# A change to a kernel

A Trainium2 kernel in raw Bass. Each change is traced through the code before it is run; then its result is given, and at the end why.

## The inputs

From the reference program:

~~~python
kernel_name = 'mk_xattn_seq_d4_seqx_r8_4ece1c'
~~~

The reference program's inputs, by name, type and shape:

~~~text
x: float32 [4, 256, 160]
ctx_768: float32 [4, 512, 96]
L0_xattn_Wq: float32 [160, 160]
L0_xattn_Wk: float32 [96, 160]
L0_xattn_Wv: float32 [96, 160]
L0_xattn_Wo: float32 [160, 160]
L0_xattn_bo: float32 [160]
L1_xattn_n1_g: float32 [160]
L1_xattn_n1_b: float32 [160]
L1_xattn_q1: float32 [160, 160]
L1_xattn_k1: float32 [160, 160]
L1_xattn_v1: float32 [160, 160]
L1_xattn_o1_w: float32 [160, 160]
L1_xattn_o1_b: float32 [160]
L1_xattn_n2_g: float32 [160]
L1_xattn_n2_b: float32 [160]
L1_xattn_q2: float32 [160, 160]
L1_xattn_k2: float32 [96, 160]
L1_xattn_v2: float32 [96, 160]
L1_xattn_o2_w: float32 [160, 160]
L1_xattn_o2_b: float32 [160]
L1_xattn_n3_g: float32 [160]
L1_xattn_n3_b: float32 [160]
L1_xattn_ff_w1: float32 [160, 1280]
L1_xattn_ff_b1: float32 [1280]
L1_xattn_ff_w2: float32 [640, 160]
L1_xattn_ff_b2: float32 [160]
L2_xattn_Wq: float32 [160, 160]
L2_xattn_Wk: float32 [96, 160]
L2_xattn_Wv: float32 [96, 160]
L2_xattn_Wq_ca: float32 [4, 160]
L2_xattn_Wk_ca: float32 [96, 160]
L2_xattn_Wv_ca: float32 [96, 160]
L2_xattn_Wout: float32 [160, 160]
L2_xattn_b_out: float32 [160]
L3_xattn_n1_g: float32 [160]
L3_xattn_n1_b: float32 [160]
L3_xattn_q1: float32 [160, 160]
L3_xattn_k1: float32 [160, 160]
L3_xattn_v1: float32 [160, 160]
L3_xattn_o1_w: float32 [160, 160]
L3_xattn_o1_b: float32 [160]
L3_xattn_n2_g: float32 [160]
L3_xattn_n2_b: float32 [160]
L3_xattn_q2: float32 [160, 160]
L3_xattn_k2: float32 [96, 160]
L3_xattn_v2: float32 [96, 160]
L3_xattn_o2_w: float32 [160, 160]
L3_xattn_o2_b: float32 [160]
L3_xattn_n3_g: float32 [160]
L3_xattn_n3_b: float32 [160]
L3_xattn_ff_w1: float32 [160, 1280]
L3_xattn_ff_b1: float32 [1280]
L3_xattn_ff_w2: float32 [640, 160]
L3_xattn_ff_b2: float32 [160]
~~~

## The kernel

This version passes the check below. Parts that the changes do not touch are left out, as marked.

~~~python
from contextlib import ExitStack
import numpy as np
import concourse.bass as bass
from concourse import mybir
F32 = mybir.dt.float32
FR = mybir.dt.float32r
ALU = mybir.AluOpType
ACT = mybir.ActivationFunctionType
AX = mybir.AxisListType
B, SQ, D = 4, 256, 160
SK, C = 512, 96
P = 128
TQ = SQ // P
DH = D // 2
FF = 4 * D
FC = FF // P
NCA = 4
NENC = SK - NCA
EPS = 1e-5
ATT = {
    0: dict(kind="cross", H=20, dh=8, sr=32, nq=SQ, nk=SK, hps=2, hpm=1),
    1: dict(kind="self", H=20, dh=8, sr=32, nq=SQ, nk=SQ, hps=2, hpm=2),
# ... lines 23 to 28 left out
PHASES = [(0,), (1,), (2,), (4, 3), (5,), (6,)]
WARM_UP = 4
LAST_WARM = 4
LAST_FEED = ("ff3", B - 1)
N_CONST = 8
N_ST = 2
N_SP = 3
N_MX = 2
N_P = 8
RING = 4
RUN = 1
PV_LAG = 2
FIRST_W = 3
K_LEAD = 4
TAIL = 40
BG_LEAD = 11
M_LEAD = 8
W_MAIN = {"q0": (0, 160), "o0": (160, 320), "q3": (320, 480), "o3": (480, 640)}
W_BLOCK = {"qkv": (0, 480), "o1": (480, 640), "q2": (640, 800), "o2": (800, 960), "w1": (960, 2240)}
W_CTX = {0: (0, 320), 3: (320, 640), "ca": (640, 960)}
BIAS = {0: 0, 1: 1, 2: 2, "ff1": 3, 3: 4, 5: 5, 6: 6, "ff3": 7}
LNS = {1: 0, 2: 1, "ff1": 2, 5: 3, 6: 4, "ff3": 5}
PHASE = {u: ph for ph, us in enumerate(PHASES) for u in us}
def instance(u, b):
    return B * PHASE[u] + b
def chunk_rows(nk, c):
    return min(P, nk - P * c)
def of(u):
    return P // ATT[u]["sr"]
def half(u, h):
    return h % of(u) // (of(u) // 2)
def same_half(u, qd):
    hs = range(4 * qd, 4 * qd + 4)
    return [[h for h in hs if half(u, h) == k] for k in range(2)]
def runs(u):
    n_c = -(-ATT[u]["nk"] // P)
    return [list(range(c, min(c + RUN, n_c))) for c in range(0, n_c, RUN)]
def items_of(u, qd):
    a, tiles = ATT[u], q_tiles(u)
    per = [[(t, rows, hs[i:i + a["hpm"]]) for i in range(0, 2, a["hpm"]) for t, rows in tiles] for hs in same_half(u, qd)]
    return [item for both in zip(per[1], per[0]) for item in both]
def q_tiles(u):
    return [(t, P) for t in range(TQ)] if ATT[u]["nq"] == SQ else [(TQ, ATT[u]["nq"])]
def merge(one, other):
    out, j = [], 0
    for i, s in enumerate(one):
        out.append(s)
        while j < (i + 1) * len(other) // len(one):
            out.append(other[j])
            j += 1
    return out + other[j:]
def ctx_keys(u, b):
    s = []
    for pair in range(2):
        s += [("kv_proj", u, b, t) for t in (2 * pair, 2 * pair + 1)]
        s += [("k_tr", u, b, pair, gg) for gg in range(3 if ATT[u]["sr"] == 32 else 2)]
    return s
def queries(u, b):
    return [("q_proj", u, b)] + [("q_tr", u, b, gg) for gg in range(3 if ATT[u]["sr"] == 32 else 2)]
def normed(tag, b):
    return [("ln", tag, b), ("norm", tag, b), ("h_tr", tag, b)]
def before(ph, b):
    if ph == 0:
        return [[("ctx_tr", b)] + ctx_keys(0, b), [("h_tr", 0, b)] + queries(0, b)]
    if ph in (1, 4):
        u = PHASES[ph][0]
        return [normed(u, b) + [("qkv_proj", u, b, t) for t in range(TQ)] + [("k_tr", u, b, 0, gg) for gg in range(3)]
                + [("q_tr", u, b, gg) for gg in range(3)]]
    if ph == 3:
        return [[("ca_q", b), ("q_tr", 4, b, 0)] + ctx_keys(3, b) + [("ca_kv", b), ("x_keys", b), ("k_tr", 4, b, 0, 0), ("k_tr", 4, b, 0, 1)],
                [("h_tr", 3, b)] + queries(3, b)]
    u = PHASES[ph][0]
    return [normed(u, b) + queries(u, b), ctx_keys(u, b)]
def behind(ph, b):
    def output(u):
        return [("x_bias", u, b)] + [("o_nat", u, b, i) for i in range(3)] + [("o_tr", u, b), ("o_proj", u, b)]
    def feed(tag):
        first = [("ln", tag, b), ("x_bias", tag, b), ("norm", tag, b), ("h_tr", tag, b)]
        if (tag, b) == LAST_FEED:
            return first + [(kind, tag, b, i) for i in range(3) for kind in ("ff_g", "ff_a")] + [("ff_o", tag, b)]
        return (first + [("ff_g", tag, b, i) for i in range(3)] + [("gelu", tag, b)]
                + [("ff_a", tag, b, i) for i in range(3)] + [("ff_o", tag, b)])
# ... lines 111 to 114 left out
def last_rows(b):
    return [("o_nat", 4, b, 0), ("c_tr", b), ("c_q", b), ("c_s", b), ("c_norm", b), ("c_p", b)]
def plan():
    quads, slots, span = [], [], []
# ... lines 119 to 133 left out
    def put(s, rank, step):
        due[step] = (s, rank, len(due))
    for q in quads:
        n, s0 = q["n"], q["start"]
        w = FIRST_W if q["first"] else len(quads[n - 1]["slots"])
        hi = s0 - M_LEAD
        lo = hi - w
        m = len(q["items"])
        if ATT[q["u"]]["sr"] == 32:
            put(lo - K_LEAD, 0, ("kdma", n))
        for i in range(m):
            put(lo + (i * w) // m, 1, ("max", n, i))
        put(hi, 2, ("negm", n))
# ... lines 147 to 154 left out
    def spread(lo, hi, steps):
        for i, step in enumerate(steps):
            put(lo + i * max(hi - lo, 1) / len(steps), 4, step)
    for k in range(len(PHASES) * B):
        ph, b = divmod(k, B)
        lists = before(ph, b)
        spread(span[k - 1][0] - lead if k else -80, span[k][0] - lead, spread_lists(lists))
        first = [("k_tr", 0, 0, 1, 2), ("q_tr", 0, 0, 2)] if k == 1 else []
        stages[k % 2].append((first, lists))
        last = {u: [q["n"] for q in quads if q["b"] == b and q["u"] == u][-1] for u in PHASES[ph]}
        until = span[k + 1][1] if k + 1 < len(span) else total + TAIL
# ... lines 166 to 172 left out
    order = simulate(quads, slots, due, stages)
    return order, quads, slots
def takes_buffer(step):
    kind = step[0]
    if kind in ("kv_proj", "qkv_proj", "k_tr", "x_keys"):
        u, b = (4, step[1]) if kind == "x_keys" else step[1:3]
        last = kind == "k_tr" and step[4] == (1 if ATT[u]["sr"] == 64 else 2)
        return "ks", (u, b, step[3] // 2 if kind == "kv_proj" else step[3] if kind == "k_tr" else 0), last
    if kind in ("ff_g", "gelu", "ff_a", "ff_o"):
        return None if step[1:3] == LAST_FEED else ("gate", step[2], kind == "ff_o")
    if kind == "ca_q" or kind == "q_tr" and step[1] == 4:
        return "qs_ca", step[1] if kind == "ca_q" else step[2], kind == "q_tr"
    if kind in ("q_proj", "q_tr") and step[1] == 3:
        return "qs_enc", step[2], kind == "q_tr" and step[3] == 1
    if kind in ("c_tr", "c_q", "c_s", "c_norm", "c_p", "c_o") or kind == "o_nat" and step[1] == 4:
        return "c", step[2 if kind == "o_nat" else 1], kind == "c_o"
    return None
def ring_places(quads):
    own = [q["n"] for q in quads if ATT[q["u"]]["sr"] == 32]
    return {n: (i % RING, i // RING, own[i - RING] if i >= RING else None) for i, n in enumerate(own)}
def spread_lists(lists):
    return merge(*lists) if len(lists) == 2 else lists[0]
def cost(step, quads):
    kind = step[0]
    act = lambda *ns: [("act", sum(60 + 0.834 * n for n in ns))]
    dve = lambda *ns: [("dve", sum(60 + 1.05 * n for n in ns))]
    f32 = lambda n: 1.67 * n
    if kind in ("kdma", "max", "negm", "mtr", "pv", "oev", "st"):
        q = [q for q in quads if step[1] in q["slots"]][0] if kind == "st" else quads[step[1]]
        u = q["u"]
        a = ATT[u]
        nq, nk, groups = a["nq"], a["nk"], 4 * a["sr"] // P
    elif kind in ("kv_proj", "k_tr", "q_tr", "q_proj", "qkv_proj", "o_nat") and len(step) > 2:
        a = ATT[step[1]]
        n_g = a["H"] * a["sr"] // P
    if kind == "kdma":
        return 0, [("dma", 2600)]
    if kind == "low":
        return 0, dve(*{"kv_proj": [160], "qkv_proj": [160, 160], "q_proj": [320], "ca_q": [160]}[step[1][0]])
    if kind == "max":
        rows = a["hpm"] * nk
        return 4 + 0.45 * rows, [("dve", 60 + 1.05 * rows)]
    if kind == "negm":
        return 0, [("dve", 280)]
    if kind == "mtr":
        return TR * groups * len(q_tiles(u)), dve(groups * nq)
    if kind == "st":
        return 236, act(a["hps"] * a["nq"])
    if kind == "pv":
        return len(runs(u)[step[2]]) * nq * 1.57, []
    if kind == "oev":
        return 0, act(nq)
    if kind in ("k_tr", "q_tr"):
        if step[1] == 4 and kind == "q_tr":
            return 4 * TR, act(4 * C)
        n = min(2, n_g - 2 * step[-1])
        return 2 * n * TR, act(n * SQ)
    if kind == "o_nat":
        n = len(parts_of(step[1], step[3]))
        return n * TR, dve(4 * n, 32 * n, LINK)
    if kind in ("ff_g", "ff_a"):
        n = min(2, FC - 2 * step[3])
        return n * f32(2 * SQ), (act if kind == "ff_g" else dve)(*n * [SQ])
    return {
        "ctx_tr": (4 * TR, act(32, 512)), "kv_proj": (f32(320), act(320, 160)),
        "q_proj": (f32(640), act(640)), "qkv_proj": (f32(960), act(320, 320, 160)),
        "h_tr": (4 * TR, act(256, 256)), "o_tr": (4 * TR, act(256, 256)),
        "o_proj": (f32(640), dve(320)), "ln": (0, [("dve", 760), ("pool", 910)]), "norm": (0, dve(200, 200)),
        "x_bias": (0, [("pool", 821)]), "x_keys": (0, act(640, 320) + dve(320)),
        "gelu": (0, [("act", 3700)]), "ff_o": (f32(10 * D), dve(320)), "ca_q": (f32(160), act(320)),
        "ca_kv": (350, dve(32, 32, 160)), "c_tr": (2 * TR, act(96, 96)), "c_q": (f32(4 * 96), act(96, 96)),
        "c_s": (f32(64), dve(32, 32) + act(32)), "c_norm": (0, dve(32, 8, 32)), "c_p": (f32(256), act(256)), "c_o": (f32(512), dve(256, 256)),
        "store": (0, []),
    }[kind]
LINK = 60
TR = 109
HANDOFF = 210
MODE = 95
DMA_LATENCY = 2000
def read_out(q):
    if q["qd"] or q["b"] < 2 and PHASE[q["u"]] == 0:
        return []
    ph, b = divmod(instance(q["u"], q["b"]) - 2, B)
    if q["u"] == 4:
        return [("o_nat", 4, b, 0)] if ph == 3 else []
    u = PHASES[ph][-1]
    return [("o_nat", u, b, 0 if u == 3 else 2)]
def simulate(quads, slots, due, stages):
    streams = [[("st", s) for s in range(len(slots))], [], [], []]
    places = ring_places(quads)
    for q in quads:
        n = q["n"]
        streams[1] += [("kdma", n)] * (n in places) + [("max", n, i) for i in range(len(q["items"]))] + [("negm", n)]
        streams[2].append(("mtr", n))
        streams[3] += [("pv", n, i) for i in range(len(runs(q["u"])))] + [("oev", n)]
    last_of, last_quad = {}, {}
    for q in quads:
        last_quad[instance(q["u"], q["b"])] = q
    for step in due:
        if step[0] in ("k_tr", "q_tr"):
# ... lines 273 to 279 left out
    def free(step, k):
        if k < 0:
            return []
        q = last_quad[k]
        if step[0] == "k_tr" and ATT[q["u"]]["sr"] == 32:
            return [("max", q["n"], len(q["items"]) - 1)]
        return [("oev", q["n"])]
    def needs(step):
        if step[0] == "q_tr" and step[1] == 4:
            return data_needs(step) + ([("oev", max(q["n"] for q in quads if q["u"] == 4 and q["b"] == step[2] - 2))] if step[2] >= 2 else [])
        return data_needs(step) + (free(step, instance(4 if step[0] == "x_keys" else step[1], step[1 if step[0] == "x_keys" else 2])
                                        - (2 if step[0] == "k_tr" else 3))
                                   if step[0] in ("kv_proj", "qkv_proj", "x_keys", "k_tr", "q_tr") else [])
    def data_needs(step):
        kind = step[0]
# ... lines 295 to 297 left out
            return [last_of["k_tr", q["u"], q["b"]]] + ([("st", quads[before]["slots"][-1])] if before is not None else [])
        if kind == "max":
            q = quads[step[1]]
            return [last_of["q_tr", q["u"], q["b"]], ("kdma", q["n"]) if q["n"] in places else last_of["k_tr", q["u"], q["b"]]]
        if kind == "negm":
            return [("max", step[1], len(quads[step[1]]["items"]) - 1)] + ([("mtr", step[1] - 1)] if step[1] else [])
        if kind == "mtr":
# ... lines 305 to 322 left out
        if kind in ("q_proj", "qkv_proj"):
# ... lines 324 to 331 left out
        if kind in ("ln", "x_bias"):
# ... lines 333 to 337 left out
        if kind in ("ff_g", "ff_a"):
# ... lines 339 to 353 left out
    def lane(step):
        if step[0] == "st":
            return half(slots[step[1]]["u"], slots[step[1]]["heads"][0])
        if step[0] == "max":
            return half(quads[step[1]]["u"], quads[step[1]]["items"][step[2]][2][0])
        return None
    def shape(step):
        return "rows" if step[0] in ("st", "max") else "columns" if step[0] == "pv" else "full"
    def pe_free(step):
        if shape(step) != mode:
            return max(lanes) + MODE
        return max(clock["pe"], max(lanes) if mode != "rows" else lanes[lane(step)])
    done, order, uses, maxes = {}, [], [], []
# ... lines 367 to 394 left out
        key, start, li, step = best
# ... lines 396 to 400 left out
        pe, after = cost(step, quads)
# ... lines 402 to 412 left out
        if step[0] in LOW:
            uses.append(("low", step))
            active_low.append([("low", step)])
        elif step[0] in SPARE:
# ... lines 417 to 420 left out
SPARE = {"ctx_tr", "kv_proj", "k_tr", "q_proj", "q_tr", "qkv_proj", "o_nat", "o_tr", "o_proj", "h_tr", "ff_g", "ff_a",
         "ff_o", "ca_q", "ca_kv", "c_tr", "c_q", "c_s", "c_p", "c_o", "mtr"}
LOW = {"kv_proj", "qkv_proj", "q_proj", "ca_q"}
SIGNALS = {
# ... lines 425 to 429 left out
ROWS_FROM = {1: ("o_proj", 0), 2: ("o_proj", 1), "ff1": ("o_proj", 2), 3: ("ff_o", "ff1"), 5: ("o_proj", 3),
             6: ("o_proj", 5), "ff3": ("o_proj", 6)}
def parts_of(u, i):
    if u == 4:
        return [(qd, 0, C) for qd in range(2)]
    if u == 3:
        return [(qd, t, P) for t in range(TQ) for qd in range(2)]
    return [(qd, i, P) for qd in range(4)] if i < 2 else [(4, t, P) for t in range(TQ)]
def build(nc, io):
    order, quads, slots = plan()
    value, seen, turn, uses = {}, {}, {}, 0
    for step in order:
# ... lines 442 to 448 left out
        if step[0] in SPARE:
            turn[step] = (uses % N_SP, uses // N_SP)
            uses += 1
    def slot_value(name, s):
        return value[name, ("st", s)]
    with ExitStack() as ctx:
        def sb(name, shape, dt=F32):
            return ctx.enter_context(nc.sbuf_tensor(name, shape, dt))
        def sem(name):
            return ctx.enter_context(nc.semaphore(name))
        st_ps = [ctx.enter_context(nc.psum_tensor(f"st_ps{i}", [P, 512], F32)) for i in range(N_ST)]
        mx_ps = [ctx.enter_context(nc.psum_tensor(f"mx_ps{i}", [P, 512], F32)) for i in range(N_MX)]
        pv_ps = ctx.enter_context(nc.psum_tensor("pv_ps", [P, 512], F32))
        sp_ps = [ctx.enter_context(nc.psum_tensor(f"sp_ps{i}", [P, 512], F32)) for i in range(N_SP)]
# ... lines 463 to 477 left out
        def two(name, shape, dt=F32):
            return B // 2 * [sb(f"{name}{i}", shape, dt) for i in range(2)]
        def three(name, shape, dt=F32):
            return [sb(f"{name}{i}", shape, dt) for i in range(3)]
# ... lines 482 to 488 left out
        hT_out = sb("hT_out", [P, 2, SQ])
        ctxT = [sb(f"ctxT{b}", [P, SK]) for b in range(B)]
        caT8 = [sb(f"caT8{b}", [C, 32]) for b in range(B)]
        kdense = two("kdense", [P, 5, SK], FR)
        kca = two("kca", [P, 2, SQ], FR)
        v20 = three("v20", [P, 4, 20, 9])
        v8 = three("v8", [P, 6, 8, 21])
        qs20 = two("qs20", [P, TQ, 20, 32], FR)
# ... lines 497 to 501 left out
        oTc = two("oTc", [P, 2, C])
        kbd = two("kbd", [DH, 2, 32])
        vbd = two("vbd", [32, D])
        ks20 = sb("ks20", [P, 2, 20, 32], FR)
        ks8 = sb("ks8", [P, 2, 8, 64], FR)
        mn20 = sb("mn20", [P, TQ, P], FR)
        mn8 = sb("mn8", [P, TQ, 2, P], FR)
        ring = sb("ring", [P, RING, 2, SK], FR)
        probs = sb("probs", [P, N_P, 512])
        gate = sb("gate", [P, FC, SQ])
        stats = [sb(f"stats{i}", [P, TQ, 6]) for i in range(3)]
# ... lines 513 to 524 left out
        S = {name: sem(name) for name in SIGNALS}
        spare_full = [sem(f"spare_full{i}") for i in range(N_SP)]
        spare_taken = [sem(f"spare_taken{i}") for i in range(N_SP)]
        ring_in = [sem(f"ring_in{i}") for i in range(RING)]
        s_in = [sem(f"inputs_in{b}") for b in range(B)]
        s_x = [sem(f"rows_in{b}") for b in range(B)]
        s_ident, s_wc = sem("ident_in"), sem("context_weights_in")
# ... lines 532 to 535 left out
        act_link = sem("act_link")
        pool_link = sem("pool_link")
        s_out = sem("stored")
        s_w, s_wq = sem("weights_in"), sem("first_query_weights_in")
        s_identr = sem("rounded_identity_ready")
        s_warm = sem("warm_up_source_ready")
        s_zero = sem("ring_and_sums_ready")
        s_keys, s_query = sem("key_stacks_ready"), sem("query_stacks_ready")
        places = ring_places(quads)
        def side(u, h):
            k = half(u, h)
            return slice(64 * k, 64 * k + 64)
        def key_op(n, h):
            u, b = quads[n]["u"], quads[n]["b"]
            g = h // of(u)
            if n in places:
                return ring[side(u, h), places[n][0], h % 2, :]
            if u == 4:
                return (kca[b][:, g, :] if g < 2 else kdense[b][:, 4, (g - 2) * SQ:(g - 1) * SQ])[side(u, h), :]
            return kdense[b][side(u, h), g, :]
        def query_rows(u, b, h):
            return query_op(u, b)[side(u, h), h // of(u), :]
        used_after, count = {}, 0
        for step in order:
# ... lines 560 to 567 left out
        def query_op(u, b):
            return qTc[b] if ATT[u]["kind"] == "ca" else qT[instance(u, b) % 3]
        def values(u, b):
            return (v20 if ATT[u]["dh"] == 8 else v8)[instance(u, b) % 3]
        def ends(tag, b):
            return b == B - 1 and tag in (6, "ff3")
        def hidden(tag, b):
            return out_hidden(tag, b) if tag in ("ff1", "ff3") else hT_in[b]
        def natural(tag, b):
            return out_natural(tag, b) if tag in ("ff1", "ff3") else nat_in[b]
        def out_hidden(tag, b):
            return hT_in[B - 1] if ends(tag, b) else hT_out
        def out_natural(tag, b):
            return nat_in[B - 1] if ends(tag, b) else nat_out
        def biased(tag, b):
            return nat_in[B - 2] if ends(tag, b) else xb
        def gate_of(tag, b):
            return gate_end if ends(tag, b) else gate
        def moments(tag, b):
            i = 2 if tag in ("ff1", "ff3") and not ends(tag, b) else b % 2
            return stats[i], mv[i], rstd[i]
        def taken(eng, step):
            b, k = turn[step]
            eng.wait_ge(spare_taken[b], k + 1)
        def query_stack(u, b):
            return qs20[b] if ATT[u]["sr"] == 32 else qs8
        def block_in(eng, u, b):
            eng.wait_ge(s_blk[0 if u in (1, 2) else 1], 48)
        def wts(name, lo=0, hi=None):
            a, b = W_BLOCK[name]
            return slice(a + lo, a + hi if hi is not None else b)
        def context_in(sp, b):
            sp.dma_start(ctx_n[b], io["ctx"][b].rearrange("(t r) c -> r t c", r=P)).then_inc(s_in[b], 16)
        def rows_in(sp, b):
            sp.dma_start(x[b][:, :, :], io["x"][b].rearrange("(t r) d -> r t d", r=P)).then_inc(s_x[b], 16)
        with nc.Block() as block:
            @block.sync
            def _(sp):
                def block_weights(k):
                    sp.dma_start(wb[:, :, :], io["w_blk"][k % 2]).then_inc(s_blk[k], 16)
                    for dst, src in ((wd, "w_down"), (wbc, "w_blkc")):
                        sp.dma_start(dst[:, :], io[src][k % 2]).then_inc(s_blk[k], 16)
                def last_rows_in(b):
                    sp.dma_start(ca_n[b][:, :], io["ctx"][b][NENC:SK, :]).then_inc(s_ca[b], 16)
                context_in(sp, 0)
                sp.dma_start(ident[:, :], io["ident"]).then_inc(s_ident, 16)
                rows_in(sp, 0)
                sp.dma_start(wc[:, :], io["w_ctx"]).then_inc(s_wc, 16)
                first = W_MAIN["q0"][1]
                sp.dma_start(wm[:, :, 0:first], io["w_main"][:, :, 0:first]).then_inc(s_wq, 16)
                for b in range(1, B):
                    context_in(sp, b)
                    rows_in(sp, b)
                sp.dma_start(wm[:, :, first:], io["w_main"][:, :, first:]).then_inc(s_w, 16)
                sp.dma_start(bias[:, :], io["bias"].broadcast_to([P, 8 * D])).then_inc(s_w, 16)
                for dst, src in ((lncols, "lncols"), (kmask, "kmask")):
                    sp.dma_start(dst[:, :, :], io[src]).then_inc(s_w, 16)
                for dst, src in ((cols, "cols"), (wqca, "w_qca"), (spread, "spread"), (vmask, "vmask")):
                    sp.dma_start(dst[:, :], io[src]).then_inc(s_w, 16)
                for b in range(2):
                    last_rows_in(b)
                block_weights(0)
                sp.wait_ge(s_zero, 1)
                for step in order:
                    if step[0] == "kdma":
                        n = step[1]
                        u, b, qd = quads[n]["u"], quads[n]["b"], quads[n]["qd"]
                        a = ATT[u]
                        taken(sp, [s for s in order if s[0] == "k_tr" and s[1] == u and s[2] == b][-1])
                        at, _, before = places[n]
                        if before is not None:
                            sp.wait_ge(S["scores_full"], quads[before]["slots"][-1] + 1)
                        for j in range(4):
                            rows = slice(32 * j, 32 * j + 32)
                            sp.dma_start(ring[rows, at, j % 2, 0:a["nk"]].bitcast(F32),
                                         kdense[b][rows, qd, 0:a["nk"]].bitcast(F32)).then_inc(ring_in[at], 16)
                    elif step == ("ff_o", "ff1", B - 1):
                        taken(sp, step)
                        block_weights(1)
                    elif step[0] == "ca_q" and step[1] + 2 < B:
                        taken(sp, step)
                        last_rows_in(step[1] + 2)
                    elif step[0] == "store":
                        b = step[1]
                        taken(sp, ("ff_o", "ff3", b))
                        sp.dma_start(io["out"][b].rearrange("(t r) d -> r t d", r=P), x[b][:, :, :]).then_inc(s_out, 16)
                sp.wait_ge(s_out, 16 * B)
            @block.tensor
            def _(pe):
                def take(step):
                    b, k = turn[step]
                    if k:
                        pe.wait_ge(spare_taken[b], k)
                    return sp_ps[b], spare_full[b]
                def two_part(out, lhs, rhs):
                    pe.matmul(out, lhs[:, 0, :], rhs[:, 0, :], start=True, stop=False)
                    return pe.matmul(out, lhs[:, 1, :], rhs[:, 1, :], start=False, stop=True)
                def keep_clock(n):
                    for _ in range(n):
                        pe.matmul(mx_ps[0][:, :], ident[:, :], probs[:, N_P - 1, :], start=True, stop=True)
# ... lines 668 to 670 left out
                for step in order:
# ... lines 672 to 687 left out
                    elif kind == "max":
# ... lines 689 to 692 left out
                        if i == 0:
                            last = [s for s in order if s[0] == "q_tr" and s[1] == u and s[2] == b][-1]
                            taken(pe, last)
                            if n in places:
                                pe.wait_ge(ring_in[places[n][0]], 64 * (places[n][1] + 1))
                            else:
                                taken(pe, [s for s in order if s[0] == "k_tr" and s[1] == u and s[2] == b][-1])
                        o = value["max_full", step] - 1
                        if o >= N_MX:
                            pe.wait_ge(S["max_taken"], o - N_MX + 1)
# ... lines 703 to 767 left out
                    elif kind == "k_tr":
# ... lines 769 to 777 left out
                                taken(pe, ("kv_proj", u, b, 2 * pr + t))
                        if (u, b, pr, gg) == (0, 0, 0, 0):
                            pe.wait_ge(s_identr, 1)
                        ks = ks20 if ATT[u]["sr"] == 32 else ks8
                        ng = ATT[u]["H"] // of(u)
                        for k, g in enumerate(range(2 * gg, min(2 * gg + 2, ng))):
                            for t in range(2):
                                kr = chunk_rows(ATT[u]["nk"], 2 * pr + t)
                                mm = pe.matmul(bank[:, k * SQ + t * P:k * SQ + t * P + kr],
                                               ks[0:kr, t, g * of(u):(g + 1) * of(u), :].rearrange("p h s -> p (h s)"),
                                               identr[0:kr, 0:kr], start=True, stop=True)
                        mm.then_inc(full, 1)
                    elif kind == "h_tr":
# ... lines 791 to 937 left out
            def filled(eng, step):
                b, k = turn[step]
                eng.wait_ge(spare_full[b], k + 1)
                return sp_ps[b], spare_taken[b]
            def high_slots(stack, t0, t1, rows, dh, which):
                step = 2 * dh if which == "k" else dh
                v = stack[0:rows, t0:t1, :, 0:3 * dh].rearrange("p t h (s d) -> p (t h) s d", s=3)
                return v[:, :, 0:3:2, :] if which == "k" else v[:, :, 0:2, :]
            @block.scalar
            def _(act):
                def split_high(stack, t0, t1, rows, dh, which, src):
                    out = high_slots(stack, t0, t1, rows, dh, which)
                    n = (t1 - t0) * (D // dh)
                    v = src.rearrange("p (h d) -> p h d", d=dh).unsqueeze(2).broadcast_to([rows, n, 2, dh])
                    return nc.scalar.activation(out, v, ACT.Copy)
                act.wait_ge(s_warm, 1)
                half_rows = slice(64, P)
# ... lines 955 to 959 left out
                nc.scalar.activation(identr[:, :], ident[:, :], ACT.Copy).then_inc(s_identr, 1)
                for step in order:
                    kind = step[0]
                    if step == ("kv_proj", 0, 0, 0):
                        act.wait_ge(s_keys, 1)
                    elif step == ("q_proj", 0, 0):
                        act.wait_ge(s_query, 1)
                    if kind == "st":
                        s = step[1]
# ... lines 969 to 1014 left out
                    elif kind == "k_tr":
                        _, u, b, pr, gg = step
                        bank, free = filled(act, step)
                        ng = ATT[u]["H"] // of(u)
                        n = min(2, ng - 2 * gg)
                        w = chunk_rows(ATT[u]["nk"], 2 * pr) + chunk_rows(ATT[u]["nk"], 2 * pr + 1)
                        if u == 4:
                            dst = (kca[b][:, :, :] if gg == 0 else kdense[b][:, 4, :].rearrange("p (g k) -> p g k", g=2))
                        else:
                            dst = kdense[b][:, 2 * gg:2 * gg + n, pr * SQ:pr * SQ + w]
                        nc.scalar.activation(dst, bank[:, 0:n * SQ].rearrange("p (g k) -> p g k", g=n)[:, :, 0:w], ACT.Copy).then_inc(free, 1)
                    elif kind == "h_tr":
                        _, tag, b = step
# ... lines 1028 to 1083 left out
            def _(dve):
# ... lines 1085 to 1087 left out
                    nc.vector.memset(v[:, :, :, 8:9], 1.0)
                nc.vector.memset(pv_ps[:, :], 0.0)
                nc.vector.memset(mn20[:, :, :].bitcast(F32), 0.0)
                nc.vector.memset(ring[:, :, :, :].bitcast(F32), 0.0)
                nc.vector.memset(mn8[:, :, :, :].bitcast(F32), 0.0)
                for v in v8:
                    ins = nc.vector.memset(v[:, :, :, 20:21], 1.0)
                ins.then_inc(s_zero, 1)
                def link(ins):
                    links[0] += 1
                    ins.then_inc(dve_link, 1)
                    dve.wait_ge(dve_link, links[0])
                def split_low(stack, t0, t1, rows, dh, which, src):
                    lo = dh if which == "k" else 2 * dh
                    high = stack[0:rows, t0:t1, :, 0:dh].rearrange("p t h d -> p (t h) d").bitcast(F32)
                    out = stack[0:rows, t0:t1, :, lo:lo + dh].rearrange("p t h d -> p (t h) d")
                    return nc.vector.tensor_tensor(out, src.rearrange("p (h d) -> p h d", d=dh), high, ALU.subtract)
# ... lines 1105 to 1252 left out
                        nc.vector.tensor_tensor(hv, bank[0:DH, :], hv, ALU.add).then_inc(done, 1)
            @block.gpsimd
            def _(pool):
                links, added = 5, None
                nc.gpsimd.memset(ks20[:, :, :, :].bitcast(F32), 0.0).then_inc(pool_link, 1)
                nc.gpsimd.memset(qs20[0][:, :, :, :].bitcast(F32), 0.0).then_inc(pool_link, 1)
                pool.wait_ge(pool_link, 1)
                nc.gpsimd.memset(ks20[:, :, :, 24:26].bitcast(F32), 1.0).then_inc(s_keys, 1)
                nc.gpsimd.memset(qs20[1][:, :, :, :].bitcast(F32), 0.0).then_inc(pool_link, 1)
                nc.gpsimd.memset(qs8[:, :, :, :].bitcast(F32), 0.0).then_inc(pool_link, 1)
                nc.gpsimd.memset(ks8[:, :, :, :].bitcast(F32), 0.0).then_inc(pool_link, 1)
                pool.wait_ge(pool_link, 5)
                nc.gpsimd.memset(ks8[:, :, :, 60:62].bitcast(F32), 1.0)
                nc.gpsimd.memset(halfpow[:, :], -0.5).then_inc(s_query, 1)
                pool.wait_ge(s_query, 1)
                for step in order:
                    kind = step[0]
                    if kind == "ln":
                        _, m, r = moments(*step[1:])
                        pool.wait_ge(S["var_ready"], value["var_ready", step])
                        links += 1
                        nc.gpsimd.tensor_scalar(r[:, :], m[:, :, 1], EPS, None, ALU.add).then_inc(pool_link, 1)
                        pool.wait_ge(pool_link, links)
                        nc.gpsimd.tensor_tensor(r[:, :], r[:, :], halfpow[:, :], ALU.pow).then_inc(S["rstd_ready"], 1)
                    elif kind == "x_bias":
                        _, tag, b = step
                        if tag != 0:
                            taken(pool, (*ROWS_FROM[tag], b))
                        else:
                            pool.wait_ge(s_x[b], 16)
                            if b == 0:
                                pool.wait_ge(s_w, N_CONST * 16)
                        if added is not None and not ends(tag, b):
                            taken(pool, added)
                        if not ends(tag, b):
                            added = ("o_proj" if tag in PHASE else "ff_o", tag, b)
                        c = BIAS[tag] * D
                        nc.gpsimd.tensor_tensor(biased(tag, b)[:, :, :], x[b][:, :, :],
                                                bias[:, c:c + D].unsqueeze(1).broadcast_to([P, TQ, D]), ALU.add).then_inc(S["x_biased"], 1)
def kernel(**inputs):
# ... lines 1293 to 1301 left out
    head = np.arange(D) // 20
    def halves(a):
        return a.reshape(2, DH, -1).transpose(1, 0, 2)
    def rows(a):
        return np.concatenate([a, np.zeros((P - a.shape[0], *a.shape[1:]), a.dtype)])
    kmask = np.repeat((head[:, None] == np.arange(8)[None, :]).astype(np.float32), NCA, axis=1)
    arrays = {
# ... lines 1309 to 1322 left out
        "spread": (np.arange(C)[:, None] == idx[None, :]).astype(np.float32),
        "kmask": halves(kmask),
        "vmask": kmask.T,
    }
    nc = bacc.Bacc("TRN2", target_bir_lowering=False, num_devices=1)
    arrays = {k: np.ascontiguousarray(v) for k, v in arrays.items()}
    io = {k: nc.dram_tensor("in_" + k, v.shape, mybir.dt.from_np(v.dtype), kind="ExternalInput").ap() for k, v in arrays.items()}
    io["out"] = nc.dram_tensor("out_rows", (B, SQ, D), F32, kind="ExternalOutput").ap()
# ... lines 1331 to 1334 left out
~~~

## The check

Each version is built for the chip and then run in the instruction-level simulator with its race detector on. The run must end, and the outputs must be finite and agree with the reference within bounds. A version can fail by a data race, a semaphore race, a deadlock, NaN or inf, wrong values, a read of memory that it has not written, or a refusal by the build. The simulator fills memory that was never written with NaN and refuses most reads of bytes that still belong to an earlier tile.

## Change 1, to the kernel above

~~~diff
--- before.py
+++ after.py
@@ -81,7 +81,7 @@
     s = []
     for pair in range(2):
         s += [("kv_proj", u, b, t) for t in (2 * pair, 2 * pair + 1)]
-        s += [("k_tr", u, b, pair, gg) for gg in range(3 if ATT[u]["sr"] == 32 else 2)]
+        s += [("k_tr", u, b, pair, gg) for gg in range(2)]
     return s
 def queries(u, b):
     return [("q_proj", u, b)] + [("q_tr", u, b, gg) for gg in range(3 if ATT[u]["sr"] == 32 else 2)]
@@ -92,7 +92,7 @@
         return [[("ctx_tr", b)] + ctx_keys(0, b), [("h_tr", 0, b)] + queries(0, b)]
     if ph in (1, 4):
         u = PHASES[ph][0]
-        return [normed(u, b) + [("qkv_proj", u, b, t) for t in range(TQ)] + [("k_tr", u, b, 0, gg) for gg in range(3)]
+        return [normed(u, b) + [("qkv_proj", u, b, t) for t in range(TQ)] + [("k_tr", u, b, 0, gg) for gg in range(2)]
                 + [("q_tr", u, b, gg) for gg in range(3)]]
     if ph == 3:
         return [[("ca_q", b), ("q_tr", 4, b, 0)] + ctx_keys(3, b) + [("ca_kv", b), ("x_keys", b), ("k_tr", 4, b, 0, 0), ("k_tr", 4, b, 0, 1)],
@@ -139,8 +139,7 @@
         hi = s0 - M_LEAD
         lo = hi - w
         m = len(q["items"])
-        if ATT[q["u"]]["sr"] == 32:
-            put(lo - K_LEAD, 0, ("kdma", n))
+        put(lo - K_LEAD, 0, ("kdma", n))
         for i in range(m):
             put(lo + (i * w) // m, 1, ("max", n, i))
         put(hi, 2, ("negm", n))
@@ -159,7 +158,7 @@
         ph, b = divmod(k, B)
         lists = before(ph, b)
         spread(span[k - 1][0] - lead if k else -80, span[k][0] - lead, spread_lists(lists))
-        first = [("k_tr", 0, 0, 1, 2), ("q_tr", 0, 0, 2)] if k == 1 else []
+        first = [("k_tr", 0, 0, 1, 1), ("q_tr", 0, 0, 2)] if k == 1 else []
         stages[k % 2].append((first, lists))
         last = {u: [q["n"] for q in quads if q["b"] == b and q["u"] == u][-1] for u in PHASES[ph]}
         until = span[k + 1][1] if k + 1 < len(span) else total + TAIL
@@ -176,7 +175,7 @@
     kind = step[0]
     if kind in ("kv_proj", "qkv_proj", "k_tr", "x_keys"):
         u, b = (4, step[1]) if kind == "x_keys" else step[1:3]
-        last = kind == "k_tr" and step[4] == (1 if ATT[u]["sr"] == 64 else 2)
+        last = kind == "k_tr" and step[4] == 1
         return "ks", (u, b, step[3] // 2 if kind == "kv_proj" else step[3] if kind == "k_tr" else 0), last
     if kind in ("ff_g", "gelu", "ff_a", "ff_o"):
         return None if step[1:3] == LAST_FEED else ("gate", step[2], kind == "ff_o")
@@ -188,8 +187,15 @@
         return "c", step[2 if kind == "o_nat" else 1], kind == "c_o"
     return None
 def ring_places(quads):
-    own = [q["n"] for q in quads if ATT[q["u"]]["sr"] == 32]
-    return {n: (i % RING, i // RING, own[i - RING] if i >= RING else None) for i, n in enumerate(own)}
+    return [(q["n"] % RING, q["n"] // RING, q["n"] - RING if q["n"] >= RING else None) for q in quads]
+def key_windows(u):
+    return (0, 128, 192) if ATT[u]["dh"] == 8 else (0, 120, 192)
+def key_rows(u, h):
+    w = 2 * ATT[u]["dh"]
+    return [(g, w * h - lo) for g, lo in enumerate(key_windows(u)) if lo <= w * h and w * h + w <= lo + P][0]
+def renewed(quads, n):
+    before = ring_places(quads)[n][2]
+    return before is not None and ATT[quads[n]["u"]]["sr"] == 32 and ATT[quads[before]["u"]]["sr"] == 64
 def spread_lists(lists):
     return merge(*lists) if len(lists) == 2 else lists[0]
 def cost(step, quads):
@@ -202,11 +208,11 @@
         u = q["u"]
         a = ATT[u]
         nq, nk, groups = a["nq"], a["nk"], 4 * a["sr"] // P
-    elif kind in ("kv_proj", "k_tr", "q_tr", "q_proj", "qkv_proj", "o_nat") and len(step) > 2:
+    elif kind in ("kv_proj", "q_tr", "q_proj", "qkv_proj", "o_nat") and len(step) > 2:
         a = ATT[step[1]]
         n_g = a["H"] * a["sr"] // P
     if kind == "kdma":
-        return 0, [("dma", 2600)]
+        return 0, [("dma", 4700)]
     if kind == "low":
         return 0, dve(*{"kv_proj": [160], "qkv_proj": [160, 160], "q_proj": [320], "ca_q": [160]}[step[1][0]])
     if kind == "max":
@@ -222,8 +228,11 @@
         return len(runs(u)[step[2]]) * nq * 1.57, []
     if kind == "oev":
         return 0, act(nq)
-    if kind in ("k_tr", "q_tr"):
-        if step[1] == 4 and kind == "q_tr":
+    if kind == "k_tr":
+        n = 2 - step[4]
+        return 2 * n * TR, act(n * SQ)
+    if kind == "q_tr":
+        if step[1] == 4:
             return 4 * TR, act(4 * C)
         n = min(2, n_g - 2 * step[-1])
         return 2 * n * TR, act(n * SQ)
@@ -234,11 +243,11 @@
         n = min(2, FC - 2 * step[3])
         return n * f32(2 * SQ), (act if kind == "ff_g" else dve)(*n * [SQ])
     return {
-        "ctx_tr": (4 * TR, act(32, 512)), "kv_proj": (f32(320), act(320, 160)),
-        "q_proj": (f32(640), act(640)), "qkv_proj": (f32(960), act(320, 320, 160)),
+        "ctx_tr": (4 * TR, act(32, 512)), "kv_proj": (f32(320), act(160, 160)),
+        "q_proj": (f32(640), act(640)), "qkv_proj": (f32(960), act(160, 320, 160)),
         "h_tr": (4 * TR, act(256, 256)), "o_tr": (4 * TR, act(256, 256)),
         "o_proj": (f32(640), dve(320)), "ln": (0, [("dve", 760), ("pool", 910)]), "norm": (0, dve(200, 200)),
-        "x_bias": (0, [("pool", 821)]), "x_keys": (0, act(640, 320) + dve(320)),
+        "x_bias": (0, [("pool", 821)]), "x_keys": (0, act(320, 320) + dve(320)),
         "gelu": (0, [("act", 3700)]), "ff_o": (f32(10 * D), dve(320)), "ca_q": (f32(160), act(320)),
         "ca_kv": (350, dve(32, 32, 160)), "c_tr": (2 * TR, act(96, 96)), "c_q": (f32(4 * 96), act(96, 96)),
         "c_s": (f32(64), dve(32, 32) + act(32)), "c_norm": (0, dve(32, 8, 32)), "c_p": (f32(256), act(256)), "c_o": (f32(512), dve(256, 256)),
@@ -262,7 +271,7 @@
     places = ring_places(quads)
     for q in quads:
         n = q["n"]
-        streams[1] += [("kdma", n)] * (n in places) + [("max", n, i) for i in range(len(q["items"]))] + [("negm", n)]
+        streams[1] += [("kdma", n)] + [("max", n, i) for i in range(len(q["items"]))] + [("negm", n)]
         streams[2].append(("mtr", n))
         streams[3] += [("pv", n, i) for i in range(len(runs(q["u"])))] + [("oev", n)]
     last_of, last_quad = {}, {}
@@ -281,7 +290,7 @@
         if k < 0:
             return []
         q = last_quad[k]
-        if step[0] == "k_tr" and ATT[q["u"]]["sr"] == 32:
+        if step[0] == "k_tr":
             return [("max", q["n"], len(q["items"]) - 1)]
         return [("oev", q["n"])]
     def needs(step):
@@ -298,7 +307,7 @@
             return [last_of["k_tr", q["u"], q["b"]]] + ([("st", quads[before]["slots"][-1])] if before is not None else [])
         if kind == "max":
             q = quads[step[1]]
-            return [last_of["q_tr", q["u"], q["b"]], ("kdma", q["n"]) if q["n"] in places else last_of["k_tr", q["u"], q["b"]]]
+            return [last_of["q_tr", q["u"], q["b"]], ("kdma", q["n"])]
         if kind == "negm":
             return [("max", step[1], len(quads[step[1]]["items"]) - 1)] + ([("mtr", step[1] - 1)] if step[1] else [])
         if kind == "mtr":
@@ -489,8 +498,8 @@
         hT_out = sb("hT_out", [P, 2, SQ])
         ctxT = [sb(f"ctxT{b}", [P, SK]) for b in range(B)]
         caT8 = [sb(f"caT8{b}", [C, 32]) for b in range(B)]
-        kdense = two("kdense", [P, 5, SK], FR)
-        kca = two("kca", [P, 2, SQ], FR)
+        kdense = two("kdense", [P, 3, SK], FR)
+        kca = two("kca", [P, 3, SQ], FR)
         v20 = three("v20", [P, 4, 20, 9])
         v8 = three("v8", [P, 6, 8, 21])
         qs20 = two("qs20", [P, TQ, 20, 32], FR)
@@ -502,8 +511,9 @@
         oTc = two("oTc", [P, 2, C])
         kbd = two("kbd", [DH, 2, 32])
         vbd = two("vbd", [32, D])
-        ks20 = sb("ks20", [P, 2, 20, 32], FR)
-        ks8 = sb("ks8", [P, 2, 8, 64], FR)
+        ks = sb("ks", [P, 2, 2 * D], FR)
+        ks20 = ks[:, :, :].rearrange("p t (h s) -> p t h s", s=16)
+        ks8 = ks[:, :, :].rearrange("p t (h s) -> p t h s", s=40)
         mn20 = sb("mn20", [P, TQ, P], FR)
         mn8 = sb("mn8", [P, TQ, 2, P], FR)
         ring = sb("ring", [P, RING, 2, SK], FR)
@@ -525,6 +535,7 @@
         S = {name: sem(name) for name in SIGNALS}
         spare_full = [sem(f"spare_full{i}") for i in range(N_SP)]
         spare_taken = [sem(f"spare_taken{i}") for i in range(N_SP)]
+        ring_ready = [sem(f"ring_ready{i}") for i in range(RING)]
         ring_in = [sem(f"ring_in{i}") for i in range(RING)]
         s_in = [sem(f"inputs_in{b}") for b in range(B)]
         s_x = [sem(f"rows_in{b}") for b in range(B)]
@@ -539,20 +550,17 @@
         s_w, s_wq = sem("weights_in"), sem("first_query_weights_in")
         s_identr = sem("rounded_identity_ready")
         s_warm = sem("warm_up_source_ready")
-        s_zero = sem("ring_and_sums_ready")
-        s_keys, s_query = sem("key_stacks_ready"), sem("query_stacks_ready")
+        s_query = sem("query_stacks_ready")
         places = ring_places(quads)
         def side(u, h):
             k = half(u, h)
             return slice(64 * k, 64 * k + 64)
+        def region(u, h):
+            return h % 2 if of(u) == 4 else h % 4 // 2
         def key_op(n, h):
-            u, b = quads[n]["u"], quads[n]["b"]
-            g = h // of(u)
-            if n in places:
-                return ring[side(u, h), places[n][0], h % 2, :]
-            if u == 4:
-                return (kca[b][:, g, :] if g < 2 else kdense[b][:, 4, (g - 2) * SQ:(g - 1) * SQ])[side(u, h), :]
-            return kdense[b][side(u, h), g, :]
+            return ring[side(quads[n]["u"], h), places[n][0], region(quads[n]["u"], h), :]
+        def dense_keys(u, b):
+            return kca[b] if u == 4 else kdense[b]
         def query_rows(u, b, h):
             return query_op(u, b)[side(u, h), h // of(u), :]
         used_after, count = {}, 0
@@ -607,6 +615,8 @@
                     sp.dma_start(wb[:, :, :], io["w_blk"][k % 2]).then_inc(s_blk[k], 16)
                     for dst, src in ((wd, "w_down"), (wbc, "w_blkc")):
                         sp.dma_start(dst[:, :], io[src][k % 2]).then_inc(s_blk[k], 16)
+                def ring_rows_in(at):
+                    sp.dma_start(ring[:, at, :, :], io["ring_rows"].bitcast(FR)).then_inc(ring_ready[at], 16)
                 def last_rows_in(b):
                     sp.dma_start(ca_n[b][:, :], io["ctx"][b][NENC:SK, :]).then_inc(s_ca[b], 16)
                 context_in(sp, 0)
@@ -618,6 +628,8 @@
                 for b in range(1, B):
                     context_in(sp, b)
                     rows_in(sp, b)
+                    ring_rows_in(b - 1)
+                ring_rows_in(B - 1)
                 sp.dma_start(wm[:, :, first:], io["w_main"][:, :, first:]).then_inc(s_w, 16)
                 sp.dma_start(bias[:, :], io["bias"].broadcast_to([P, 8 * D])).then_inc(s_w, 16)
                 for dst, src in ((lncols, "lncols"), (kmask, "kmask")):
@@ -627,7 +639,6 @@
                 for b in range(2):
                     last_rows_in(b)
                 block_weights(0)
-                sp.wait_ge(s_zero, 1)
                 for step in order:
                     if step[0] == "kdma":
                         n = step[1]
@@ -637,10 +648,19 @@
                         at, _, before = places[n]
                         if before is not None:
                             sp.wait_ge(S["scores_full"], quads[before]["slots"][-1] + 1)
-                        for j in range(4):
-                            rows = slice(32 * j, 32 * j + 32)
-                            sp.dma_start(ring[rows, at, j % 2, 0:a["nk"]].bitcast(F32),
-                                         kdense[b][rows, qd, 0:a["nk"]].bitcast(F32)).then_inc(ring_in[at], 16)
+                        if renewed(quads, n):
+                            ring_rows_in(at)
+                            sp.wait_ge(ring_ready[at], 32)
+                        elif before is None:
+                            sp.wait_ge(ring_ready[at], 16)
+                        dh, keys = a["dh"], dense_keys(u, b)
+                        for h in range(4 * qd, 4 * qd + 4):
+                            g, r = key_rows(u, h)
+                            to, k = a["sr"] * (h % of(u)), region(u, h)
+                            sp.dma_start(ring[to:to + 2 * dh, at, k, 0:a["nk"]].bitcast(F32),
+                                         keys[r:r + 2 * dh, g, 0:a["nk"]].bitcast(F32)).then_inc(ring_in[at], 16)
+                            sp.dma_start(ring[to + 2 * dh:to + 3 * dh, at, k, 0:a["nk"]].bitcast(F32),
+                                         keys[r:r + dh, g, 0:a["nk"]].bitcast(F32)).then_inc(ring_in[at], 16)
                     elif step == ("ff_o", "ff1", B - 1):
                         taken(sp, step)
                         block_weights(1)
@@ -693,10 +713,7 @@
                         if i == 0:
                             last = [s for s in order if s[0] == "q_tr" and s[1] == u and s[2] == b][-1]
                             taken(pe, last)
-                            if n in places:
-                                pe.wait_ge(ring_in[places[n][0]], 64 * (places[n][1] + 1))
-                            else:
-                                taken(pe, [s for s in order if s[0] == "k_tr" and s[1] == u and s[2] == b][-1])
+                            pe.wait_ge(ring_in[places[n][0]], 128 * (places[n][1] + 1))
                         o = value["max_full", step] - 1
                         if o >= N_MX:
                             pe.wait_ge(S["max_taken"], o - N_MX + 1)
@@ -778,13 +795,11 @@
                                 taken(pe, ("kv_proj", u, b, 2 * pr + t))
                         if (u, b, pr, gg) == (0, 0, 0, 0):
                             pe.wait_ge(s_identr, 1)
-                        ks = ks20 if ATT[u]["sr"] == 32 else ks8
-                        ng = ATT[u]["H"] // of(u)
-                        for k, g in enumerate(range(2 * gg, min(2 * gg + 2, ng))):
+                        for k, lo in enumerate(key_windows(u)[2 * gg:2 * gg + 2]):
                             for t in range(2):
                                 kr = chunk_rows(ATT[u]["nk"], 2 * pr + t)
                                 mm = pe.matmul(bank[:, k * SQ + t * P:k * SQ + t * P + kr],
-                                               ks[0:kr, t, g * of(u):(g + 1) * of(u), :].rearrange("p h s -> p (h s)"),
+                                               ks[0:kr, t, lo:lo + P],
                                                identr[0:kr, 0:kr], start=True, stop=True)
                         mm.then_inc(full, 1)
                     elif kind == "h_tr":
@@ -940,15 +955,14 @@
                 eng.wait_ge(spare_full[b], k + 1)
                 return sp_ps[b], spare_taken[b]
             def high_slots(stack, t0, t1, rows, dh, which):
-                step = 2 * dh if which == "k" else dh
-                v = stack[0:rows, t0:t1, :, 0:3 * dh].rearrange("p t h (s d) -> p (t h) s d", s=3)
-                return v[:, :, 0:3:2, :] if which == "k" else v[:, :, 0:2, :]
+                n = 1 if which == "k" else 2
+                return stack[0:rows, t0:t1, :, 0:n * dh].rearrange("p t h (s d) -> p (t h) s d", s=n)
             @block.scalar
             def _(act):
                 def split_high(stack, t0, t1, rows, dh, which, src):
                     out = high_slots(stack, t0, t1, rows, dh, which)
                     n = (t1 - t0) * (D // dh)
-                    v = src.rearrange("p (h d) -> p h d", d=dh).unsqueeze(2).broadcast_to([rows, n, 2, dh])
+                    v = src.rearrange("p (h d) -> p h d", d=dh).unsqueeze(2).broadcast_to([rows, n, 1 if which == "k" else 2, dh])
                     return nc.scalar.activation(out, v, ACT.Copy)
                 act.wait_ge(s_warm, 1)
                 half_rows = slice(64, P)
@@ -960,9 +974,7 @@
                 nc.scalar.activation(identr[:, :], ident[:, :], ACT.Copy).then_inc(s_identr, 1)
                 for step in order:
                     kind = step[0]
-                    if step == ("kv_proj", 0, 0, 0):
-                        act.wait_ge(s_keys, 1)
-                    elif step == ("q_proj", 0, 0):
+                    if step == ("q_proj", 0, 0):
                         act.wait_ge(s_query, 1)
                     if kind == "st":
                         s = step[1]
@@ -1015,13 +1027,9 @@
                     elif kind == "k_tr":
                         _, u, b, pr, gg = step
                         bank, free = filled(act, step)
-                        ng = ATT[u]["H"] // of(u)
-                        n = min(2, ng - 2 * gg)
+                        n = 2 - gg
                         w = chunk_rows(ATT[u]["nk"], 2 * pr) + chunk_rows(ATT[u]["nk"], 2 * pr + 1)
-                        if u == 4:
-                            dst = (kca[b][:, :, :] if gg == 0 else kdense[b][:, 4, :].rearrange("p (g k) -> p g k", g=2))
-                        else:
-                            dst = kdense[b][:, 2 * gg:2 * gg + n, pr * SQ:pr * SQ + w]
+                        dst = dense_keys(u, b)[:, 2 * gg:2 * gg + n, pr * SQ:pr * SQ + w]
                         nc.scalar.activation(dst, bank[:, 0:n * SQ].rearrange("p (g k) -> p g k", g=n)[:, :, 0:w], ACT.Copy).then_inc(free, 1)
                     elif kind == "h_tr":
                         _, tag, b = step
@@ -1088,11 +1096,9 @@
                     nc.vector.memset(v[:, :, :, 8:9], 1.0)
                 nc.vector.memset(pv_ps[:, :], 0.0)
                 nc.vector.memset(mn20[:, :, :].bitcast(F32), 0.0)
-                nc.vector.memset(ring[:, :, :, :].bitcast(F32), 0.0)
                 nc.vector.memset(mn8[:, :, :, :].bitcast(F32), 0.0)
                 for v in v8:
-                    ins = nc.vector.memset(v[:, :, :, 20:21], 1.0)
-                ins.then_inc(s_zero, 1)
+                    nc.vector.memset(v[:, :, :, 20:21], 1.0)
                 def link(ins):
                     links[0] += 1
                     ins.then_inc(dve_link, 1)
@@ -1253,16 +1259,10 @@
                         nc.vector.tensor_tensor(hv, bank[0:DH, :], hv, ALU.add).then_inc(done, 1)
             @block.gpsimd
             def _(pool):
-                links, added = 5, None
-                nc.gpsimd.memset(ks20[:, :, :, :].bitcast(F32), 0.0).then_inc(pool_link, 1)
+                links, added = 3, None
                 nc.gpsimd.memset(qs20[0][:, :, :, :].bitcast(F32), 0.0).then_inc(pool_link, 1)
-                pool.wait_ge(pool_link, 1)
-                nc.gpsimd.memset(ks20[:, :, :, 24:26].bitcast(F32), 1.0).then_inc(s_keys, 1)
                 nc.gpsimd.memset(qs20[1][:, :, :, :].bitcast(F32), 0.0).then_inc(pool_link, 1)
                 nc.gpsimd.memset(qs8[:, :, :, :].bitcast(F32), 0.0).then_inc(pool_link, 1)
-                nc.gpsimd.memset(ks8[:, :, :, :].bitcast(F32), 0.0).then_inc(pool_link, 1)
-                pool.wait_ge(pool_link, 5)
-                nc.gpsimd.memset(ks8[:, :, :, 60:62].bitcast(F32), 1.0)
                 nc.gpsimd.memset(halfpow[:, :], -0.5).then_inc(s_query, 1)
                 pool.wait_ge(s_query, 1)
                 for step in order:
@@ -1302,6 +1302,11 @@
     head = np.arange(D) // 20
     def halves(a):
         return a.reshape(2, DH, -1).transpose(1, 0, 2)
+    ring_rows = np.zeros((P, 2, SK), np.float32)
+    for j in range(4):
+        ring_rows[32 * j + 24:32 * j + 26, j % 2] = 1.0
+    for k in range(2):
+        ring_rows[64 * k + 60:64 * k + 62] = 1.0
     def rows(a):
         return np.concatenate([a, np.zeros((P - a.shape[0], *a.shape[1:]), a.dtype)])
     kmask = np.repeat((head[:, None] == np.arange(8)[None, :]).astype(np.float32), NCA, axis=1)
@@ -1323,6 +1328,7 @@
         "spread": (np.arange(C)[:, None] == idx[None, :]).astype(np.float32),
         "kmask": halves(kmask),
         "vmask": kmask.T,
+        "ring_rows": ring_rows,
     }
     nc = bacc.Bacc("TRN2", target_bir_lowering=False, num_devices=1)
     arrays = {k: np.ascontiguousarray(v) for k, v in arrays.items()}
~~~

### Trace

1. The diff in order.
- `ctx_keys`, `before`, `first`, `takes_buffer`: k_tr now has groups 0 and 1 only.
- `plan`, `simulate`: every quad gets a kdma, and needs and costs follow.
- `ring_places` becomes a list. `key_windows`, `key_rows` and `renewed` are new.
- `kdense` goes from 5 to 3 groups, and `kca` from 2 to 3.
- One `ks` of [P,2,320] replaces two stacks; `ks20` and `ks8` are views of it.
- `ring_ready[0..3]` is added; `s_zero` and `s_keys` are removed.
- `ring_rows_in` loads a DRAM pattern on the sync queue. kdma becomes eight DMAs and the PE waits for 128 per use.
- k_tr transposes windows of 128 columns. ACT writes one high copy of the keys instead of two.
- The ring memset and the ks memsets go; pool `links` starts at 3.
- The host array `ring_rows` is added.

2. Do the windows cover all heads? For dh=8, w=16: heads 0–7 lie in window 0, 8–15 in window 128, and 16–19 in window 192 at offsets 64 to 112. For dh=20, w=40: heads 0–2 (0 to 120) are in window 0, 3–5 in window 120 at 0, 40 and 80, and 6 and 7 in window 192 at 48 and 88, ending at 128. The last window ends at 192+128 = 320, the width of `ks`. Every head is whole in one window.

3. Is `ks` fully written? `high_slots` with n=1 writes `0:dh` of each head, and `split_low` writes `dh:2*dh`. With s=16 and s=40 that is every column, so the removed memsets leave no unwritten column. The source is broadcast to [rows, n, 1, dh], matching the output.

4. Can the shared `ks` be overwritten while the PE still reads it? `takes_buffer` already gave both stacks the single name "ks". ACT drains each k_tr through `filled(act, step)`, which waits for the PE's transpose, before any later step of its own list. The DVE low part reads what ACT wrote afterwards. This includes x_keys following a k_tr of another instance, so the alias adds no unordered write.

5. Ring contents for sr=32. Head h goes to rows `32*(h%4)`, region h%2: 16 rows high and low, then 8 rows high, then ones at 24:26. `ring_rows` sets `32*j+24:32*j+26` in region j%2. It also sets 60:62 and 124:126 in both regions, which are offsets 28:30 of slots 1 and 3. The query stack holds zeros there from the `qs20` memset, so the product adds 0.

6. Ring contents for sr=64. Rows `64*(h%2)` to +60 are overwritten in region h%4//2, and four heads fill all four combinations. The ones at 24:26, 56:58 and their +64 partners are overwritten. Rows 60:62 keep ones and 62:64 zeros.

7. Going back to sr=32, old keys would remain in the opposite region. The printed uses place sr=64 only in phase 3: the `range(3)` groups and the lone qs8 users, 3 and 4, point there, though part of ATT is not printed. Phases 0–2 have 5·4·3 = 60 quads and phase 3 has 4·(2+2) = 16. So n = 76, 77, 78, 79 have `before` 72 to 75, and each slot is renewed once. `ring_ready` goes from 16 to 32, matching `sp.wait_ge(ring_ready[at], 32)`.

8. Ring semaphores: 4 heads × 2 DMAs × 16 = 128 per use. n=0 waits for 128, n=4 for 256, and n=115 (slot 3, use 28) for 3712. The next batch on a slot is issued only after `scores_full` of the previous occupant, whose PE reads followed the previous wait. No increment of a later use can fill an earlier wait.

9. Removing `s_zero` also removed one path by which the PE learned of the `pv_ps` and `v20` memsets. Quad 0 reaches pv through max, negm and mtr, whose DVE work comes later on the same strict FIFO queue than those memsets, so a later DVE increment stands for them. Some of the waits are in unprinted lines.

10. Pool: three memsets increment `pool_link`, then halfpow increments `s_query`. `links` = 3 gives a first wait of 4, which matches. Each Q7 core takes its share in order and completion needs all eight cores, so halfpow's completion follows those memsets.

11. Are kdma's new operands legal? `ring[...].bitcast(F32)` and `keys[...].bitcast(F32)` are both F32. Source and destination are 2·dh or dh rows by nk columns, with partitions only in dim 0. They are plain copies on SP.

12. Is `ring_rows_in` legal? Its line is `sp.dma_start(ring[:, at, :, :], io["ring_rows"].bitcast(FR))`. The shapes agree, [128,2,512] on both sides. The destination is allocated `FR` and is not bitcast here, unlike step 11. The Trainium skill ("DMA: Bandwidth & Descriptors") states that a float32r source is read as float32, so a float32r destination always counts as a cast. It adds that a cast during DMA belongs to the GpSimd queue alone, and that this is enforced when the kernel is built.

13. Does the source's `.bitcast(FR)` rescue it? By that rule it does not: the source is still taken as float32 while the destination stays float32r. The queue is `nc.sync`, a hardware descriptor queue. The first such call is `ring_rows_in(b - 1)` with b=1, slot 0, so it is met while the program is being emitted, before any simulated instruction. The printed passing version has no DMA into an FR destination; its only ring DMA viewed both ends as F32.

14. SBUF space: `kdense` shrinks by 2·2·2048 = 8192 bytes, `kca` grows by 2·1024 = 2048, and the stacks go from 5120+4096 to 2560. The total falls.

15. Weighing: data placement, counts and buffer reuse all close. The one fault found is the sync-queue DMA into a float32r destination, certain on every schedule and met at build time. `plan` and `data_needs` are partly left out, so a lesser fault may sit there. The forecast is that the build refuses the kernel at `ring_rows_in`.

Verdict before the run: the build refuses it (chance of passing: 13 in 100).

### Result

The version was refused by the build.

~~~text
ValueError: only gpsimd can initiate dmas that cast (dtypes that differ, or float32r to float32r), but attempted to cast in_=AP(tensor=DRamTensorHandle(name='in_ring_rows', shape=VecI64([128, 2, 512]), dtype=dt.float32r, base_partition=0, manual_sbuf_range=None, manual_base_name=None, donated_from=None), offset=0, ap=[[1024, 128], [512, 2], [1, 512]], const_val=None, runtime_checks=(), dep_tracking_offset=None) to out=AP(tensor=SBTensorHandle(name='ring', shape=VecI64([128, 4, 2, 512]), dtype=dt.float32r, base_partition=0, manual_sbuf_range=None, manual_base_name=None, donated_from=None), offset=0, ap=[[4096, 128], [512, 2], [1, 512]], const_val=None, runtime_checks=(), dep_tracking_offset=None)
  line 1337, in kernel: build(nc, io)
  line 612, in build: @block.sync
  line 631, in _: ring_rows_in(b - 1)
  line 619, in ring_rows_in: sp.dma_start(ring[:, at, :, :], io["ring_rows"].bitcast(FR)).then_inc(ring_ready[at], 16)
~~~

## Trying a fix

Steps 12 and 13 found this fault: the message names `in_ring_rows` and `ring`, both float32r, at line 619. A repair can supply float32 at both ends on `sp`, as the kdma copies do; the helper's one line serves all its calls.

~~~diff
--- before.py
+++ after.py
@@ -617,5 +617,5 @@
                         sp.dma_start(dst[:, :], io[src][k % 2]).then_inc(s_blk[k], 16)
                 def ring_rows_in(at):
-                    sp.dma_start(ring[:, at, :, :], io["ring_rows"].bitcast(FR)).then_inc(ring_ready[at], 16)
+                    sp.dma_start(ring[:, at, :, :].bitcast(F32), io["ring_rows"]).then_inc(ring_ready[at], 16)
                 def last_rows_in(b):
                     sp.dma_start(ca_n[b][:, :], io["ctx"][b][NENC:SK, :]).then_inc(s_ca[b], 16)
~~~

Both ends are now float32, so the copy is plain and allowed on the sync queue; 0.0 and 1.0 keep their bits, and shapes and counts stay. The refusal came in the first engine block, so it may have hidden a fault in the tensor, scalar or vector code, partly left out. The printed ring counts of 128 and 32 and the buffer reuse close, so a pass is more likely than not. Chance of passing: 77 in 100.

The patched version was refused by the build.

~~~text
DOES NOT COMPILE: [INTERNAL_ERROR] [NCC_INLA001] Unhandled exception with message: === BIR verification failed ===
Reason: Instruction output is consumed by FP32r matmult I-1409 but is not rounded to FP32r
Instruction: I-59
Opcode: DMACopy
Instruction Source: (DMACopy: I-59)Source Kernel "kernel:"File "kernel.py",line 619
Output index: 0
Argument AP:
Access Pattern: [[4096,128],[1,1024]]
Offset: 0
Memory Location: {ring}@SB<0,177888>(128x16384)#Internal DebugInfo: <ring||[128, 4, 2, 512]>
[cut]
~~~

### A second try, on top of the first

The dtype refusal is gone; the first patch fell short, hiding a second rule. The message, cut short, says DMACopy `I-59` from line 619 writes `ring` at offset 0, 1024 elements on 128 partitions, unrounded, though FP32r matmult `I-1409` consumes it. Slot 0 holds 2·512 = 1024 such elements. The host pattern is plain float32; change 1 put this load in place of the ring memset. The kdma copies also view `ring` as F32, but their source `kdense` is written by ACT into FR. A repair must likewise supply an on-chip source already rounded: the pattern loads into an F32 tile, ACT copies it to an FR tile as for `identr`, and `ring_rows_in` copies from there, after a wait, for the first fills and renewals.

~~~diff
--- before.py
+++ after.py
@@ -518,4 +518,6 @@
         mn8 = sb("mn8", [P, TQ, 2, P], FR)
         ring = sb("ring", [P, RING, 2, SK], FR)
+        ring_src = sb("ring_src", [P, 2, SK])
+        ring_seed = sb("ring_seed", [P, 2, SK], FR)
         probs = sb("probs", [P, N_P, 512])
         gate = sb("gate", [P, FC, SQ])
@@ -537,4 +539,5 @@
         spare_taken = [sem(f"spare_taken{i}") for i in range(N_SP)]
         ring_ready = [sem(f"ring_ready{i}") for i in range(RING)]
+        s_seed, s_seeded = sem("ring_pattern_in"), sem("ring_pattern_rounded")
         ring_in = [sem(f"ring_in{i}") for i in range(RING)]
         s_in = [sem(f"inputs_in{b}") for b in range(B)]
@@ -617,5 +620,5 @@
                         sp.dma_start(dst[:, :], io[src][k % 2]).then_inc(s_blk[k], 16)
                 def ring_rows_in(at):
-                    sp.dma_start(ring[:, at, :, :].bitcast(F32), io["ring_rows"]).then_inc(ring_ready[at], 16)
+                    sp.dma_start(ring[:, at, :, :].bitcast(F32), ring_seed[:, :, :].bitcast(F32)).then_inc(ring_ready[at], 16)
                 def last_rows_in(b):
                     sp.dma_start(ca_n[b][:, :], io["ctx"][b][NENC:SK, :]).then_inc(s_ca[b], 16)
@@ -629,6 +632,5 @@
                     context_in(sp, b)
                     rows_in(sp, b)
-                    ring_rows_in(b - 1)
-                ring_rows_in(B - 1)
+                sp.dma_start(ring_src[:, :, :], io["ring_rows"]).then_inc(s_seed, 16)
                 sp.dma_start(wm[:, :, first:], io["w_main"][:, :, first:]).then_inc(s_w, 16)
                 sp.dma_start(bias[:, :], io["bias"].broadcast_to([P, 8 * D])).then_inc(s_w, 16)
@@ -640,4 +642,7 @@
                     last_rows_in(b)
                 block_weights(0)
+                sp.wait_ge(s_seeded, 1)
+                for at in range(RING):
+                    ring_rows_in(at)
                 for step in order:
                     if step[0] == "kdma":
@@ -973,4 +978,6 @@
                 act.wait_ge(s_ident, 16)
                 nc.scalar.activation(identr[:, :], ident[:, :], ACT.Copy).then_inc(s_identr, 1)
+                act.wait_ge(s_seed, 16)
+                nc.scalar.activation(ring_seed[:, :, :], ring_src[:, :, :], ACT.Copy).then_inc(s_seeded, 1)
                 for step in order:
                     kind = step[0]
~~~

Every ring DMA now copies from an ACT-written FR tile, the form the check accepted from `kdense`. The tiles add 2·4096 = 8192 bytes per partition against 12800 freed by step 14's figures. `sp` queues all its start-up loads before waiting, so no wait cycle shows. `ring_ready` still counts 16 and 32. Left-out lines and the simulator run, not yet reached, remain the risk; a pass is more likely than not. Chance of passing: 77 in 100.

The patched version passed the check.

The run confirms both refusals are gone; it tested no hunk alone, and the patched version was not run on a chip. The patch cures the fault for the check. The pattern holds only 0.0 and 1.0, which rounding leaves as they are, so the ACT copy changes no value. It gives up 8192 of the 12800 freed bytes and the early issue of the first ring fills.

"the first patch fell short, hiding a second rule": the dtype refusal hid it. "must likewise supply an on-chip source already rounded": that is too strict, since ACT or DVE could also write the rounded pattern straight into the slots as FR. A casting load on the GpSimd queue was not run.

## Why change 1 failed

Two build rules meet in the load that change 1 adds. By the Trainium skill's page "DMA: Bandwidth & Descriptors", only the GpSimd queue may start a DMA that casts, and a float32r destination always counts as a cast. Naming float32r at both ends does not help, as the first message says. The kdma copies escape because both ends carry `.bitcast(F32)`.

That view alone is not enough. By the second message, the output of this DMA copy is consumed by an FP32r matmul and is refused because it is not rounded to FP32r. A plain copy from the host array does not round. Before the change, the ring's writers were a memset and the kdma copies from the on-chip tiles `kdense`, and the build accepted both. The patched version likewise copies the pattern into the ring from an on-chip tile.

On a chip. The build refuses this version, so no program exists and nothing reaches a chip.

The trace in hindsight. The forecast of a build refusal was right. Step 12 decided it, and step 13 correctly ruled out the source bitcast and named slot 0 as the first call. The trace did not foresee the rounding rule, which the same load broke once its dtypes were mended; step 15 looked for further faults only in left-out code.

Step 7 takes units 3 and 4 as the only sr=64 users and assumes quads numbered in phase order, though `ATT` and `plan` are partly left out; step 9 rests partly on unprinted waits. The refusals test neither, nor the window arithmetic, the count of 128 per use or the shared `ks`. The patched version keeps those and passes, which supports them in the simulator only.

To carry over. When a change adds a DMA on any queue but GpSimd's into a tile allocated as float32r, check that both ends are viewed as one dtype other than float32r, such as F32; giving the source the float32r dtype as well still counts as a cast, and the build refuses it. If an FP32r matmul reads the tile, check also that such a copy does not come straight from a kernel input: here the build refused that one as not rounded to FP32r, and accepted the copies from the on-chip tiles `kdense` and `ring_seed`.
